# A change to a kernel

A Trainium2 kernel in raw Bass. Each change is traced through the code before it is run; then its result is given, and at the end why.

## The inputs

From the reference program:

~~~python
kernel_name = 'mk_recurrent_d1_jaxref_r4_b4a310'
~~~

The reference program's inputs, by name, type and shape:

~~~text
L0_attn_x: float32 [8, 512, 512]
L0_attn_Wq: float32 [512, 512]
L0_attn_Wk: float32 [512, 512]
L0_attn_Wv: float32 [512, 512]
L0_attn_Wo: float32 [512, 512]
L0_ffn_w_fc: float32 [2048, 512]
L0_ffn_w_proj: float32 [512, 2048]
~~~

## The kernel

This version passes the check below. Parts that the changes do not touch are left out, as marked.

~~~python
import itertools
from contextlib import ExitStack
import concourse.bass as bass
from concourse import mybir
F32 = mybir.dt.float32
I32 = mybir.dt.int32
F16 = mybir.dt.float16
BF16 = mybir.dt.bfloat16
ALU = mybir.AluOpType
ACT = mybir.ActivationFunctionType
AX_X = mybir.AxisListType.X
P = 128
NB, S, D = 8, 512, 512
H, DK = 16, 32
NF = DK // 2
F = 4 * D
NT = S // P
ND = D // P
FC = F // P
HS = P // NF
GH = P // DK
NG = H // GH
KS = 3 * DK
SPLITS = 3
KM = KS + SPLITS
HH = H // 2
LN2 = 0.6931471805599453
LOG2_CENTRE = 0.0430357
SCALE_FLOOR = 2.0 ** -7
GUESS_AFTER = 24
LSE_AFTER = {27: 0, 28: 1, 29: 2, 30: 3}
TURN_AFTER = 34
MAX_COPY_AFTER = 35
ROPE_SHRINK = 1.0 / 16
LN_EPS, BIT_EPS = 1e-5, 1e-6
MASKED = -1e30
LIFT = 1.5 * 2 ** 23
KEY_COLS = [0, 512, 1024, 896]
PROBS = 1280
ROUNDS = [r for g in range(0, H, GH) for r in [(3, h, 1) for h in range(g, g + GH)] + [(0, g, GH)]
          + [(2, h, 1) for h in range(g, g + GH)] + [(1, g, 2), (1, g + 2, 2)]]
NR = len(ROUNDS)
SHORT = [r for r in range(NR) if ROUNDS[r][0] == 0]
LONG = [r for r in range(NR) if ROUNDS[r][0] > 0]
SUM_LAG = 2
UP_BANKS = (1, 0, 2)
NUB = len(UP_BANKS)
NSB = 5
S_BANKS = 3 * (3, 4, 0, 2, 1) + (3, 0, 4, 2, 1) + (0, 3, 2, 4, 1) + 4 * (0, 2, 3, 4, 1)
def round_ahead_in_bank(r):
    return max((q for q in range(r) if S_BANKS[q] == S_BANKS[r]), default=None)
UP_END = {UP_BANKS[f % NUB]: f + 1 for f in range(FC)}
EARLY = 3
SQ_SLOTS = (0, 1, 3)
NSQ = len(SQ_SLOTS)
OUT_MATMULS = 3 * D // P
OUT_EARLY = 1
OUT_SCALED_AFTER = 3
OUT_BESIDE_SCORES = (NT - OUT_EARLY) * OUT_MATMULS
BIAS_DVE = 4
LN_STEPS = 9
LN_AHEAD = 6
LN_AFTER_HEADS = (3, 4, 5, 6)
RSTD_AFTER_HEAD = 7
N_ABS = 8
ABS_ACT = 3
DOWN_MATMULS = 2 * FC
DOWN_BANKS = (7, 5, 6)
N_HALF = 2 * (NT - 1)
SQ_SHRINK = 1.0 / 16
SQ_SPLIT_AFTER = {20: (0, 0), 22: (0, 1), 24: (1, 0), 27: (1, 1)}
DW = D + 2
DOWN_BESIDE_SCORES = (NT - 1) * DOWN_MATMULS
EXP_COLS = [sum(n * ((i + 1) * P + 412) if i else 940 for i, _, n in ROUNDS[:r + 1]) for r in range(NR)]
FIRST_LEAD = (0, 2, 11, 13, 16)
LEAD = (0, 4, 12, 17, 20)
def given_after_rounds(lead, total):
    return [lead[r] if r < NSB else lead[-1] + (total - lead[-1]) * EXP_COLS[r - NSB] // EXP_COLS[-1 - NSB] for r in range(NR)]
def round_behind(given, matmuls):
    return min(NR - 1, 1 + min(r for r in range(NR) if given[r] >= matmuls))
FIRST_GIVEN = given_after_rounds(FIRST_LEAD, DOWN_BESIDE_SCORES)
GIVEN = given_after_rounds(LEAD, OUT_BESIDE_SCORES + DOWN_BESIDE_SCORES)
FIRST_KEEP_DOWN = tuple(round_behind(FIRST_GIVEN, (h + 1) * DOWN_MATMULS // 2) for h in range(N_HALF))
KEEP_DOWN = tuple(round_behind(GIVEN, OUT_BESIDE_SCORES + (h + 1) * DOWN_MATMULS // 2) for h in range(N_HALF))
SCALED_AFTER = {round_behind(GIVEN, (t + 1 - OUT_EARLY) * OUT_MATMULS): t for t in range(OUT_EARLY, NT)}
RESIDUAL_AFTER = {r + 2 + half: (t, half) for r, t in SCALED_AFTER.items() for half in range(2)}
DOWN_BESIDE_EXP = (3, 3, 3, 3, 2, 2)
LAST_BANKS = (0, 1, 2, 3)
X_BANKS = (0, 1, 2, 3)
def program(nc, x, w_q, w_k, w_v, w_o, w_fc, w_proj, rope_cos, rope_sin, out, norm_row):
    with ExitStack() as ctx:
        def sb(name, shape, dt):
            return ctx.enter_context(nc.sbuf_tensor(name, shape, dt))
        def sem(name):
            return ctx.enter_context(nc.semaphore(name))
        qkT = sb("qkT", [P, 2, 2, ND, 2, 2, P], F16)
        voT = sb("voT", [P, 2, 2, ND, D], F16)
        fcT = sb("fcT", [P, ND, F], F16)
        proj_ones = sb("proj_ones", [P, FC, DW], F16)
        projT = proj_ones[:, :, 1:D + 1]
        stacks = sb("stacks", [P, 2, H, S], F16)
        q_stack, k_stack = stacks[:, 0], stacks[:, 1]
        arena = sb("arena", [P, 2, GH, PROBS], F32)
        probs = arena[:]
        arena_f = arena[:].rearrange("p a b c -> p (a b c)")
        hid = arena_f[:, 0:8192].bitcast(F16).rearrange("p (s f t) -> p s f t", s=2, f=FC)
        rope_prods = arena_f[:, 8192:10240].rearrange("p (k t) -> p k t", k=4)
        result = rope_prods
        xr_buf = sb("xr_buf", [P, NT, D], F32)
        x_sb = xr_buf[:]
        rope_sum = xr_buf[:].rearrange("p (a b) t -> p a b t", a=2)
        xh_buf = sb("xh_buf", [P, NT, D], F32)
        xhat = xh_buf[:]
        xT = sb("xT", [P, 2, ND, S], F16)
        rope_tab = sb("rope_tab", [P, 2, S], F32)
        mix = sb("mix", [P, 2, S], F32)
        rope_row = mix[:]
        norm_rows = mix[:, 0, :]
        tanh_sb = xr_buf[:]
        row_max = mix[:, 0, 0:NT * H].rearrange("p (i h) -> p i h", i=NT)
        max_parts = mix[:, 0, 64:160].bitcast(F16).rearrange("p (a i s h) -> p a i s h", a=2, i=NT, s=SPLITS)
        exp_bias = mix[:, 0, 160:224].rearrange("p (i h) -> p i h", i=NT)
        part_rest = mix[:, 0, 224:256].rearrange("p (i h) -> p i h", i=NT)
        ln_rest = mix[:, 0, 256:288].rearrange("p (i h) -> p i h", i=NT)
        row_sum = mix[:, 0, 352:416].rearrange("p (i h) -> p i h", i=NT)
        ln_guess, exp_guess = (mix[:, 0, 416 + 32 * k:448 + 32 * k].rearrange("p (i h) -> p i h", i=NT) for k in range(2))
        bn = mix[:, 0, 288:288 + 6 * NT].rearrange("p (t k) -> p t k", t=NT)
        maxT = mix[0:SPLITS * HH, 1, 0:S // 2].bitcast(F16)
        split_buf = sb("split_buf", [P, 2, 4, S], F16)
        squares = [xh_buf[:, k, :] for k in SQ_SLOTS]
        sq_sum = xh_buf[:, 2, :]
        sq_parts = xh_buf[:, 0, :].bitcast(F16).rearrange("p (a t) -> p a t", a=2)
        v_sb = sb("v_sb", [P, NT, D], F32)
        ctxT = sb("ctxT", [P, 2, NG, S], F16)
        gate_sum = sb("gate_sum", [P, NT, D + 1], F32)
        gate = gate_sum[:, :, 1:D + 1]
        gate_f = gate_sum[:].rearrange("p t c -> p (t c)")
        resid = sb("resid", [P, 2, D], F32)
        w_rowsum = sb("w_rowsum", [P, D], F16)
        ident16 = sb("ident16", [P, P], F16)
        ident32 = sb("ident32", [P, P], F32)
        mask_q = sb("mask_q", [P, P], BF16)
        minus16 = sb("minus16", [H * S // P, P], F16)
        ones32 = sb("ones32", [P, 1], F32)
        sq_grow = sb("sq_grow", [P, 2], F16)
        ones16 = sb("ones16", [P, P], F16)
        mean_var = sb("mean_var", [P, NT, 2], F32)
        ln = sb("ln", [P, 8, NT], F32)
# ... lines 149 to 158 left out
        raw_proj = arena_f[:, 0:8192].rearrange("p (c d) -> p c d", c=ND)
        rings = [split_buf[:].rearrange("p a (b s) t -> p (a b) s t", s=2),
                 arena_f[:, 0:2048].bitcast(F16).rearrange("p (b s t) -> p b s t", b=4, s=2)]
        rounded = [gate_f[:, 0:NT * D].rearrange("p (s c) -> p s c", s=2),
                   ctxT[:].rearrange("p a b t -> p (a b t)").bitcast(F32).rearrange("p (s c) -> p s c", s=2)]
        magnitudes = resid[:].rearrange("p a t -> p (a t)")
        banks = ctx.enter_context(nc.psum_tensor("banks", [P, 8, 512], F32))
        banks_f = banks[:].rearrange("p b c -> p (b c)")
        banks16 = banks[:].rearrange("p b c -> p (b c)").bitcast(F16).rearrange("p (b c) -> p b c", b=8)
        st_region = [banks[:, 0:3, :].rearrange("p b c -> p (b c)"), banks[:, 3:6, :].rearrange("p b c -> p (b c)")]
        w_dma = [sem(f"w_dma{i}") for i in range(6)]
        tab_dma, ones_dma = sem("tab_dma"), sem("ones_dma")
        consts = sem("consts")
        w_max_ready, w_max_all = sem("w_max_ready"), sem("w_max_all")
        w_abs_part, w_abs_dve, w_abs_ready, w_abs_all = sem("w_abs_part"), sem("w_abs_dve"), sem("w_abs_ready"), sem("w_abs_all")
        attn_scl_step, ffn_scl_step = sem("attn_scl_step"), sem("ffn_scl_step")
        w_hi_ready, w_unit_ready = sem("w_hi_ready"), sem("w_unit_ready")
        w_turned, w_kept = sem("w_turned"), sem("w_kept")
        divisors = sem("divisors")
        rowsum_ps, rowsum_kept = sem("rowsum_ps"), sem("rowsum_kept")
        x_dma, out_dma, max_dma = sem("x_dma"), sem("out_dma"), sem("max_dma")
        last_x_dma, last_ready = sem("last_x_dma"), sem("last_ready")
        first_x_dma = [sem(f"first_x_dma{t}") for t in range(NT)]
        resid_dma = [sem("resid_dma0"), sem("resid_dma1")]
        stack_dma = [sem("stack_dma0"), sem("stack_dma1")]
        bn_ready, mv_ready, ln_step = sem("bn_ready"), sem("mv_ready"), sem("ln_step")
        xhat_ready, row_dma, rows_dma = sem("xhat_ready"), sem("row_dma"), sem("rows_dma")
        xT_ps, xhi_ready, xlo_ready = sem("xT_ps"), sem("xhi_ready"), sem("xlo_ready")
        rope_row_ready = sem("rope_row_ready")
        qk_ps, rope_prod_ready, rope_sum_ready = sem("qk_ps"), sem("rope_prod_ready"), sem("rope_sum_ready")
        rot_hi_ready, rot_lo_ready = sem("rot_hi_ready"), sem("rot_lo_ready")
        v_ps, v_ready = sem("v_ps"), sem("v_ready")
        wo_ps, scaled_ready, result_ready = sem("wo_ps"), sem("scaled_ready"), sem("result_ready")
        fc_ps, gelu_ready = sem("fc_ps"), sem("gelu_ready")
        hid_hi_ready, hid_lo_ready = sem("hid_hi_ready"), sem("hid_lo_ready")
        sq_ready, sq_added, sq_split, sq_ps = sem("sq_ready"), sem("sq_added"), sem("sq_split"), sem("sq_ps")
        down_ps, down_kept = sem("down_ps"), sem("down_kept")
        s_ps, max_ready = sem("s_ps"), sem("max_ready")
        shifted, short_exp, short_summed = sem("shifted"), sem("short_exp"), sem("short_summed")
        exp_bias_dve, exp_bias_ready, sum_ready = sem("exp_bias_dve"), sem("exp_bias_ready"), sem("sum_ready")
        ln_guessed, guess_exp, lse_step, lse_split = sem("ln_guessed"), sem("guess_exp"), sem("lse_step"), sem("lse_split")
        maxT_ps, maxT_ready = sem("maxT_ps"), sem("maxT_ready")
        sums_read, ffn_step, var_ready, rstd_ready = sem("sums_read"), sem("ffn_step"), sem("var_ready"), sem("rstd_ready")
        ln_ready = sem("ln_ready")
        centred, tanh_ready, gate_ready = sem("centred"), sem("tanh_ready"), sem("gate_ready")
        st_ps, probs_ready, probs_masked, pv_ps = sem("st_ps"), sem("probs_ready"), sem("probs_masked"), sem("pv_ps")
        ctx_hi, ctx_lo = sem("ctx_hi"), sem("ctx_lo")
        S_Q, S_K, S_V, S_O, INV, EXP_SCALE, SVO = 0, 1, 2, 3, 4, 8, 9
        G_FC, G_PROJ, INV_G, DIV, INV_DIV, BIT_EPS_G, HALF_GP, MINUS_LIFT, SQ_SCALE, INV_EXP = 10, 11, 12, 13, 15, 17, 18, 19, 20, 21
        def col(c):
            return scl[:, c:c + 1]
        units = [("attn", m, o) for m in (2, 0, 1) for o in range(ND)]
        n_first = len(units)
        units += [("fc", o) for o in range(0, FC, 2)]
        units += [("proj", o, f) for o in (0, 2, 1, 3) for f in range(0, 4, 2)]
        n_tern = len(units) - n_first
        units += [("attn", 3, o) for o in range(ND)]
        n_units = len(units)
        fu = [n_first + k for k in range(n_tern)]
        ou = [n_first + n_tern + k for k in range(ND)]
        TURNS_AFTER_V = [[4], [5], [6], [7]]
        TURNS_AFTER_QK = [[8, 9], [10, 11], [], [], fu[0:2], fu[2:3], fu[3:4], fu[4:5]]
        TURNS_IN_UP = {0: fu[5:7], 1: fu[7:8], 2: fu[8:10], 3: fu[10:11], 4: fu[11:12], 6: fu[12:13], 7: fu[13:14], 8: fu[14:15], 9: fu[15:16]}
        MADE_AFTER_ROPE = [fu[0:2], fu[2:5], fu[5:8], fu[8:12]]
        MADE_AFTER_UP = {3: fu[12:13], 4: fu[13:14], 5: fu[14:15], 6: fu[15:16]}
        PROJ_SUMS_BEFORE_ROPE = [(), (0, 1, 2), (3, 4), ()]
        KEPT_BEFORE_ROPE = [[], fu[0:2], fu[2:5], []]
        KEPT_IN_UP = {0: fu[5:7], 1: fu[7:8], 2: fu[8:10], 3: fu[10:11], 4: fu[11:12], 6: fu[12:13], 7: fu[13:14], 8: fu[14:15], 9: fu[15:16]}
        OUT_TURNS_AFTER_QK = [[], ou[0:1], ou[1:2], ou[2:3], ou[3:4], [], [], []]
        OUT_KEPT_BEFORE_ROPE = [ou[0:1], ou[1:3], ou[3:4], []]
        def turn_bank(u):
            if u < 3:
                return (6, 7, 5)[u]
            if n_first <= u < n_first + n_tern:
                return 6 if u % 2 == n_first % 2 else 0 if u < n_first + 4 else 3
            return 6 + (u + 1) % 2
        def ring(u):
            return rings[u >= n_first][:, u % 4]
        def rounded_unit(u):
            return rounded[u // 2 % 2][:, u % 2, :]
        def raw_part(unit):
            if unit[0] == "fc":
                return raw_fc[:, unit[1]:unit[1] + 2, :].rearrange("p o d -> p (o d)")
            return raw_proj[:, unit[1], unit[2] * 512:(unit[2] + 2) * 512]
        block = ctx.enter_context(nc.Block())
        @block.sync
        def _(sp):
            def load_weight(raw, w, n):
                sp.dma_start(raw, w.rearrange("(c p) d -> p c d", p=P)).then_inc(w_dma[n], 16)
            for t in range(NT):
                sp.dma_start(x_sb[:, t, :], x[0].rearrange("(t p) d -> t p d", p=P)[t]).then_inc(first_x_dma[t], 16)
            load_weight(raw_attn[2], w_v, 2)
            load_weight(raw_attn[0], w_q, 0)
            load_weight(raw_attn[1], w_k, 1)
            sp.dma_start(rope_tab[:, 0, :], rope_cos).then_inc(tab_dma, 16)
            sp.dma_start(rope_tab[:, 1, :], rope_sin).then_inc(tab_dma, 16)
            load_weight(raw_fc, w_fc, 4)
            def load_resid(b, t):
                if t >= 2:
                    sp.wait_ge(result_ready, b * NT + t - 1)
                sp.dma_start(resid[:, t % 2, :], x[b].rearrange("(t p) d -> t p d", p=P)[t]).then_inc(resid_dma[t % 2], 16)
            def store_result(b):
                for t in range(NT):
                    sp.wait_ge(result_ready, b * NT + t + 1)
                    sp.dma_start(out[b].rearrange("(t p) d -> t p d", p=P)[t], result[:, t, :]).then_inc(out_dma, 16)
                    if t + 2 < NT:
                        load_resid(b, t + 2)
            def store_norms(b):
                sp.wait_ge(ln_ready, b + 1)
                for t in range(NT):
                    sp.dma_start(norm_row[t * P:(t + 1) * P], norm_c[:, t:t + 1]).then_inc(row_dma, 16)
            def spread_norms(b, first=False):
                sp.wait_ge(row_dma, b * NT * 16 + NT * 16)
                if not first:
                    sp.wait_ge(maxT_ready, 2 * b)
                sp.dma_start(norm_rows, norm_row.partition_broadcast(P)).then_inc(rows_dma, 16)
            def body(b, first=False, last=False):
                if not first:
                    load_resid(b - 1, 0)
                    load_resid(b - 1, 1)
                    if b == 1:
                        sp.wait_ge(xT_ps, 2 * NT)
                        load_weight(raw_attn[3], w_o, 3)
                for pair in range(4):
                    stack, heads = (q_stack, k_stack)[pair // 2], slice(HS * (pair % 2), HS * (pair % 2 + 1))
                    if pair == 0 and not first:
                        sp.wait_ge(st_ps, b * H)
                    if pair % 2 == 0 and first:
                        sp.wait_ge(w_unit_ready, n_first + FC // 4 * (1 + pair // 2))
                    if pair == 2 and first:
                        for row in range(KS, KM):
                            sp.dma_start(k_stack[row:row + 1, :, :], minus16[:, :]).then_inc(ones_dma, 16)
                    sp.wait_ge(rot_lo_ready, b * 8 + 2 * pair + 2)
                    order = ((0, 0, 1), (0, 1, 0))[pair // 2]
                    for third, part in enumerate(order):
                        for half in range(2):
                            row = third * DK + half * NF
                            sp.dma_start(stack[row:row + NF, heads, :], split_buf[:, pair % 2, 2 * part + half, :]
                                         ).then_inc(stack_dma[pair % 2], 16)
                def load_next():
                    sp.dma_start(x_sb, x[b + 1].rearrange("(t p) d -> p t d", p=P)).then_inc(x_dma, 16)
                if not last:
                    load_next()
                if not first:
                    store_result(b - 1)
                for half in range(2):
                    sp.wait_ge(maxT_ready, 2 * b + half + 1)
                    sp.dma_start(q_stack[KS:KM, HH * half:HH * (half + 1), :], maxT[:, :]).then_inc(max_dma, 16)
                if not last:
                    store_norms(b + 1)
                    spread_norms(b + 1)
            store_norms(0)
            spread_norms(0, first=True)
            load_weight(raw_proj, w_proj, 5)
# ... lines 313 to 315 left out
            body(NB - 1, last=True)
            sp.wait_ge(sums_read, 3 * NB)
            sp.dma_start(xhat, x[NB - 1].rearrange("(t p) d -> p t d", p=P)).then_inc(last_x_dma, 16)
            for t in range(NT):
                if t == 0:
                    sp.wait_ge(result_ready, (NB - 1) * NT + 1)
                else:
                    sp.wait_ge(last_ready, t)
                sp.dma_start(out[NB - 1].rearrange("(t p) d -> t p d", p=P)[t], result[:, t, :]).then_inc(out_dma, 16)
            sp.wait_ge(out_dma, NB * NT * 16)
        @block.tensor
        def _(pe):
# ... lines 328 to 342 left out
            def spread_largest(k, m, bank):
                pe.wait_ge(w_max_ready, k + 1)
                pe.matmul(banks[:, bank, 0:P], w_all[:, m:m + 1].broadcast_to([P, P]), ident32[:], start=True, stop=True).then_inc(w_max_all, 1)
            def add_magnitudes(m):
                pe.wait_ge(w_abs_ready, m + 1)
                pe.matmul(banks[:, 5 * m, 0:1], ones32[:].broadcast_to([P, P]), w_all[:, 4 + m:5 + m], start=True, stop=True
                          ).then_inc(w_abs_all, 1)
            def ternary_row_sums():
                pe.wait_ge(w_kept, n_first + n_tern)
                for f in range(FC):
                    mm = pe.matmul(banks[:, 6, :], ones16[:], projT[:, f, :], start=(f == 0), stop=(f == FC - 1))
                mm.then_inc(rowsum_ps, 1)
            def three_products(out_ap, hi_lo, n, key):
                for c in range(n):
                    for k, (a, r) in enumerate(((0, 0), (0, 1), (1, 0))):
                        lhs, rhs = hi_lo(a, r, c)
                        mm = pe.matmul(out_ap, lhs, rhs, start=(c == 0 and k == 0), stop=(c == n - 1 and k == 2))
                return mm
            def out_projection(b):
                for t in range(OUT_EARLY):
                    if t == 0:
                        pe.wait_ge(ctx_lo, b * NG + NG)
                    three_products(banks[:, 7 - t % 2, :],
                                   lambda a, r, c: (ctxT[:, a, c, t * P:(t + 1) * P], voT[:, 1, r, c, :]),
                                   NG, "o").then_inc(wo_ps, 1)
            def late_out_projection(b):
                for t in range(OUT_EARLY, NT):
                    if t >= 2:
                        pe.wait_ge(scaled_ready, b * NT + t - 1)
                    for c in range(NG):
                        for k, (a, r) in enumerate(((0, 0), (0, 1), (1, 0))):
                            mm = pe.matmul(banks[:, 7 - t % 2, :], ctxT[:, a, c, t * P:(t + 1) * P], voT[:, 1, r, c, :],
                                           start=(c == 0 and k == 0), stop=(c == NG - 1 and k == 2))
                            if c == NG - 1 and k == 2:
                                mm.then_inc(wo_ps, 1)
                            yield
            def turn_tokens(b, t, first=False):
                if t == 0 and not first:
                    pe.wait_ge(probs_ready, b * H - 1)
                if t == 3 and not first:
                    pe.wait_ge(probs_ready, b * H)
                pe.wait_ge(xhat_ready, b * NT + t + 1)
                for c in range(ND):
                    mm = pe.transpose(banks[:, X_BANKS[t], c * P:(c + 1) * P], xhat[:, t, c * P:(c + 1) * P], ident32[:])
                mm.then_inc(xT_ps, 1)
            def last_out_products(b, t, groups):
                for c in groups:
                    for k, (a, r) in enumerate(((0, 0), (0, 1), (1, 0))):
                        mm = pe.matmul(banks[:, LAST_BANKS[t], :], ctxT[:, a, c, t * P:(t + 1) * P], voT[:, 1, r, c, :],
                                       start=(c == 0 and k == 0), stop=(c == NG - 1 and k == 2))
                return mm
            def last_out_projection(b):
                pe.wait_ge(ctx_lo, b * NG + NG - 1)
                for t in range(NT):
                    last_out_products(b, t, range(1 if t < NT - 1 else 0, NG - 1))
                pe.wait_ge(ctx_lo, b * NG + NG)
                for t in range(NT):
                    last_out_products(b, t, range(NG - 1, NG)).then_inc(wo_ps, 1)
            def body(b, first=False, last=False):
# ... lines 402 to 426 left out
                            turn_weights(u, u + 1)
                        if first and (pair, half) == (1, 0):
                            add_magnitudes(0)
                        for u in OUT_TURNS_AFTER_QK[2 * pair + half] if b == 1 else []:
                            turn_weights(u, u + 1)
                if b == 1:
                    pe.wait_ge(w_kept, n_units)
                if not first:
                    out_projection(b - 1)
                def score_round(r):
                    i, h0, n = ROUNDS[r]
                    if S_BANKS[r] in UP_BANKS and r < NSB:
                        pe.wait_ge(sq_ready, b * FC + UP_END[S_BANKS[r]])
                    if r == 0:
                        for s in stack_dma:
                            pe.wait_ge(s, (b + 1) * 192)
                        pe.wait_ge(rope_prod_ready, b * 16 + 16)
                    ahead_in_bank = round_ahead_in_bank(r)
                    if ahead_in_bank in LONG:
                        pe.wait_ge(sum_ready, b * len(LONG) + LONG.index(ahead_in_bank) + 1)
                    if ahead_in_bank in SHORT:
                        pe.wait_ge(short_summed, b * len(SHORT) + SHORT.index(ahead_in_bank) + 1)
                    keys = (i + 1) * P
                    bank = banks[:, S_BANKS[r], 0:n * keys]
                    for k in range(n):
                        pe.matmul(bank[:, k * keys:(k + 1) * keys], q_stack[0:KS, h0 + k, i * P:(i + 1) * P],
                                  k_stack[0:KS, h0 + k, 0:keys], start=(k == 0), stop=False)
                    if n == 1:
                        diagonal, mask = bank[:, i * P:keys], mask_q[:]
                    else:
                        diagonal = bank.rearrange("p (h k) -> p h k", h=n)[:, :, i * P:keys]
                        mask = mask_q[:].unsqueeze(1).broadcast_to([P, n, P])
                    pe.matmul(diagonal, ident16[:], mask, start=False, stop=True).then_inc(s_ps, 1)
                for f in range(FC):
# ... lines 461 to 468 left out
                    for c in range(ND):
                        for part in range(2):
                            mm = pe.matmul(banks[:, UP_BANKS[f % NUB], :], fcT[:, c, f * P:(f + 1) * P], xT[:, part, c, :],
                                           start=(c == 0 and part == 0), stop=(c == ND - 1 and part == 1))
                    mm.then_inc(fc_ps, 1)
                    for u in TURNS_IN_UP.get(f, []) if first else []:
# ... lines 475 to 480 left out
                ahead = 0 if first else OUT_BESIDE_SCORES
                turned_in = (given_after[TURN_AFTER] - ahead + FC - 1) // FC
                def turn_lse(half, bank):
                    pe.wait_ge(lse_split, 2 * b + half + 1)
                    for i in range(NT):
                        mm = pe.transpose(banks16[0:SPLITS * HH, bank, i * P:(i + 1) * P],
                                          max_parts[:, half, i].rearrange("p s h -> p (s h)"), ident16[:])
                    mm.then_inc(maxT_ps, 1)
# ... lines 489 to 629 left out
        def _(act):
            def keep_weights(u):
                unit = units[u]
                act.wait_ge(w_turned, u + 1)
                if unit[0] != "attn":
                    lifted = banks[:, turn_bank(u):turn_bank(u) + 2, :].rearrange("p b c -> p (b c)")
# ... lines 636 to 642 left out
                else:
                    _, m, o = unit
                    src = banks16[:, turn_bank(u), :].rearrange("p (s c n) -> p s c n", s=2, c=ND)
                    if m >= 2:
                        mm = nc.scalar.copy(voT[:, m - 2, :, :, o * P:(o + 1) * P], src)
                    for part, half in [(p, h) for p in range(2) for h in range(2)] if m < 2 else []:
                        part_src = src[:, part].rearrange("p c (h f two) -> p c f h two", h=GH, two=2)[:, :, :, :, half]
                        dst = qkT[:, m, part, :, o // 2, half, :].rearrange("p c (f h) -> p c f h", h=HS)
                        mm = nc.scalar.copy(dst[:, :, :, GH * (o % 2):GH * (o % 2) + GH], part_src)
                mm.then_inc(w_kept, 1)
            def sum_magnitudes(m, k):
                raw = (raw_fc, raw_proj)[m].rearrange("p c d -> p (c d)")
                width = F * D // P // N_ABS
                if k == 0:
                    act.wait_ge(w_dma[4 + m], 16)
                if m or k:
                    act.wait_ge(w_abs_part, ABS_ACT * m + k)
                nc.scalar.activation(magnitudes, raw[:, k * width:(k + 1) * width], ACT.Abs,
                                     accum_out=w_part[:, N_ABS * m + k:N_ABS * m + k + 1]).then_inc(w_abs_part, 1)
            def normalise(b, t):
                act.wait_ge(ln_ready, b + 1)
                nc.scalar.activation(xhat[:, t, :], x_sb[:, t, :], ACT.Identity, scale=ln[:, 6, t:t + 1],
                                     bias=ln[:, 7, t:t + 1]).then_inc(xhat_ready, 1)
            def split_tokens(b, tiles=range(NT)):
                for t in tiles:
                    act.wait_ge(xT_ps, b * NT + t + 1)
                    nc.scalar.copy(xT[:, 0, :, t * P:(t + 1) * P],
                                   banks[:, X_BANKS[t], :].rearrange("p (c n) -> p c n", c=ND)).then_inc(xhi_ready, 1)
            for t in range(NT):
# ... lines 672 to 676 left out
                keep_weights(u)
            split_tokens(0, range(1, NT))
            def body(b, first=False, last=False):
                for t in range(NT):
                    act.wait_ge(v_ps, b * NT + t + 1)
                    nc.scalar.activation(v_sb[:, t, :], banks[:, t % 2, :], ACT.Copy, scale=norm_c[:, t:t + 1]).then_inc(v_ready, 1)
                    for u in TURNS_AFTER_V[t] if first else []:
                        keep_weights(u)
                for u in range(2 * ND, 3 * ND) if first else []:
                    keep_weights(u)
                    if u < 2 * ND + ABS_ACT:
                        sum_magnitudes(0, u - 2 * ND)
                def split_rotated(pair):
                    for half in range(2):
                        act.wait_ge(rope_sum_ready, b * 8 + 2 * pair + half + 1)
                        if half == 0 and pair >= 2:
                            act.wait_ge(stack_dma[pair % 2], b * 192 + 96)
                        nc.scalar.copy(split_buf[:, pair % 2, half, :], rope_sum[:, pair % 2, half, :]).then_inc(rot_hi_ready, 1)
                for pair in range(3):
                    for k in PROJ_SUMS_BEFORE_ROPE[pair] if first else []:
                        sum_magnitudes(1, k)
                    for n, u in enumerate(KEPT_BEFORE_ROPE[pair] if first else []):
                        keep_weights(u)
                        if pair == 2 and n == 1:
                            for k in range(5, N_ABS):
                                sum_magnitudes(1, k)
                    for u in OUT_KEPT_BEFORE_ROPE[pair] if b == 1 else []:
                        keep_weights(u)
                    split_rotated(pair)
                nc.scalar.preload_act_table(ACT.Gelu)
                def square(f):
                    act.wait_ge(hid_lo_ready, b * FC + f + 1)
                    if b == 1 and f == 0:
                        act.wait_ge(w_unit_ready, n_units)
                    if f > NSQ:
                        act.wait_ge(sq_added, b * (FC - 1) + f - NSQ)
                    dst = sq_sum[:] if f == 0 else squares[f % NSQ]
                    nc.scalar.activation(dst, banks[:, UP_BANKS[f % NUB], :], ACT.Square, scale=col(SQ_SCALE)).then_inc(sq_ready, 1)
                for f in range(FC):
                    act.wait_ge(fc_ps, b * FC + f + 1)
                    up = banks[:, UP_BANKS[f % NUB], :]
                    nc.scalar.activation(up, up, ACT.Gelu, scale=col(G_FC)).then_inc(gelu_ready, 1)
                    for u in KEPT_IN_UP.get(f, []) if first else []:
                        keep_weights(u)
                    if f == 0:
                        split_rotated(3)
                    if f >= 1:
                        square(f - 1)
                nc.scalar.preload_act_table(ACT.Exp)
                square(FC - 1)
                if first:
                    act.wait_ge(rowsum_ps, 1)
                    nc.scalar.copy(w_rowsum[:], banks[:, 6, :]).then_inc(rowsum_kept, 1)
                def exp_of_guess(half):
                    act.wait_ge(ln_guessed, 2 * b + half + 1)
                    nc.scalar.activation(exp_guess[:], ln_guess[:], ACT.Exp, scale=-1.0).then_inc(guess_exp, 1)
                for r, (i, h0, n) in enumerate(ROUNDS):
                    keys = (i + 1) * P
                    if r in SHORT:
                        act.wait_ge(shifted, b * len(SHORT) + SHORT.index(r) + 1)
                        block = banks[:, S_BANKS[r], 0:n * keys]
                        nc.scalar.activation(block, block, ACT.Exp, scale=col(EXP_SCALE)).then_inc(short_exp, 1)
                    else:
                        if r < BIAS_DVE:
                            act.wait_ge(exp_bias_dve, b * BIAS_DVE + r + 1)
                        else:
                            act.wait_ge(exp_bias_ready, b * (len(LONG) - BIAS_DVE) + LONG.index(r) - BIAS_DVE + 1)
                        for k in range(n):
                            block = banks[:, S_BANKS[r], k * keys:(k + 1) * keys]
# ... lines 746 to 752 left out
                    for h in range(N_HALF):
                        if r == kept_down[h]:
                            act.wait_ge(down_ps, b * (N_HALF + 1) + h + 1)
                            first_col, n = h % 2 * (D // 2 + 1), D // 2 + 1 - h % 2
                            if h // 2 == NT - 2:
                                first_col, n = 1 + h % 2 * D // 2, D // 2
                            nc.scalar.copy(gate_sum[:, h // 2, first_col:first_col + n], banks[:, DOWN_BANKS[h % 3], 0:n]).then_inc(down_kept, 1)
                exp_of_guess(1)
                for h in range(H):
                    g = h // GH
                    act.wait_ge(st_ps, b * H + h + 1)
                    if h % GH == 0 and g == 1 and not first:
                        act.wait_ge(out_dma, b * NT * 16)
                    if h % GH == 0 and g >= 2:
                        act.wait_ge(pv_ps, b * NG + g - 1)
                    nc.scalar.activation(probs[:, g % 2, h % GH, :], st_region[h % 2][:, 0:PROBS], ACT.Exp,
                                         scale=col(EXP_SCALE)).then_inc(probs_ready, 1)
                if not last:
                    split_tokens(b + 1)
                for t in range(NT):
                    act.wait_ge(centred, b * NT + NT)
                    act.wait_ge(ffn_step, b * 7 + 6)
                    nc.scalar.activation(tanh_sb[:, t, :], gate[:, t, :], ACT.Tanh,
                                         scale=gate_scale[:, 0, t:t + 1]).then_inc(tanh_ready, 1)
# ... lines 777 to 781 left out
        def _(dve):
            def largest(m):
                dve.wait_ge(w_dma[m], 16)
                nc.vector.tensor_reduce(w_all[:, m:m + 1], raw_attn[m].rearrange("p c d -> p (c d)"), AX_X, ALU.max,
                                        apply_absolute_value=True).then_inc(w_max_ready, 1)
            def attn_step(k, ins):
                ins.then_inc(attn_scl_step, 1)
                dve.wait_ge(attn_scl_step, k)
            def split_weights(u):
                _, m, o = units[u]
                if 4 <= u:
                    dve.wait_ge(w_turned, u - 3)
                nc.vector.tensor_scalar(ring(u)[:, 0, :], raw_attn[m][:, o, :], col(INV + m), None, ALU.mult).then_inc(w_hi_ready, 1)
                dve.wait_ge(w_hi_ready, u + 1 if u < n_first else u + 1 - n_tern)
                nc.vector.scalar_tensor_tensor(ring(u)[:, 1, :], raw_attn[m][:, o, :], col(INV + m), ring(u)[:, 0, :],
                                               ALU.mult, ALU.subtract).then_inc(w_unit_ready, 1)
            def total_magnitudes(m):
                dve.wait_ge(w_abs_part, ABS_ACT + N_ABS * m)
                if m == 0:
                    dve.wait_ge(w_abs_dve, N_ABS - ABS_ACT)
                nc.vector.tensor_reduce(w_all[:, 4 + m:5 + m], w_part[:, N_ABS * m:N_ABS * (m + 1)], AX_X, ALU.add).then_inc(w_abs_ready, 1)
            def ffn_scales(m):
                def step(k, ins):
                    ins.then_inc(ffn_scl_step, 1)
                    dve.wait_ge(ffn_scl_step, 4 * m + k)
# ... lines 807 to 818 left out
            def round_weights(u):
                k, m = u - n_first, int(units[u][0] == "proj")
                if k >= 4:
                    dve.wait_ge(w_turned, u - 3)
                nc.vector.tensor_scalar(rounded_unit(u), raw_part(units[u]), col(INV_DIV + m), LIFT,
                                        ALU.mult, ALU.add).then_inc(w_unit_ready, 1)
            def scale_of(k, m, bank, floor):
                at = 3 * k + 2 * (k == 3)
                dve.wait_ge(w_max_all, k + 1)
                attn_step(at + 1, nc.vector.tensor_reduce(col(m), banks[:, bank, 0:P], AX_X, ALU.max))
                if m == 1:
                    attn_step(at + 2, nc.vector.scalar_tensor_tensor(col(m), col(INV), floor, col(m), ALU.mult, ALU.max))
                else:
                    attn_step(at + 2, nc.vector.tensor_scalar(col(m), col(m), floor, None, ALU.max))
                attn_step(at + 3, nc.vector.reciprocal(col(INV + m), col(m)))
            def out_weights():
                largest(3)
                scale_of(3, 3, 6, 1e-30)
                attn_step(15, nc.vector.tensor_tensor(col(SVO), col(S_V), col(S_O), ALU.mult))
                nc.vector.tensor_scalar(gate_scale[:, 1, :], gate_scale[:, 0, :], col(SVO), None, ALU.mult).then_inc(ffn_step, 1)
                dve.wait_ge(ffn_step, 7)
                for u in ou:
                    split_weights(u)
            def absolute_sum(k):
                width = F * D // P // N_ABS
                nc.vector.tensor_reduce(w_part[:, k:k + 1], raw_fc.rearrange("p c d -> p (c d)")[:, k * width:(k + 1) * width],
                                        AX_X, ALU.add, apply_absolute_value=True).then_inc(w_abs_dve, 1)
# ... lines 846 to 878 left out
            def token_statistics(b, t):
                if b == 0:
                    dve.wait_ge(first_x_dma[t], 16)
                elif t == 0:
                    dve.wait_ge(x_dma, b * 16)
                nc.vector.bn_stats(bn[:, t, :], x_sb[:, t, :]).then_inc(bn_ready, 1)
            def join_statistics(b):
                dve.wait_ge(bn_ready, b * NT + NT)
                for t in range(NT):
                    nc.vector.bn_aggr(mean_var[:, t, :], bn[:, t, :]).then_inc(mv_ready, 1)
            def statistics(b):
                for t in range(NT):
                    token_statistics(b, t)
                join_statistics(b)
            def guess_of_lse(b, half):
                heads = slice(HH * half, HH * (half + 1))
                dve.wait_ge(sum_ready, b * len(LONG) + len(LONG) // 2 * (half + 1))
                dve.wait_ge(short_summed, b * len(SHORT) + len(SHORT) // 2 * (half + 1))
                dve.wait_ge(lse_split, 2 * b + half)
                nc.vector.tensor_scalar(ln_guess[:], row_sum[:, :, heads].bitcast(I32), LN2 / 2 ** 23, (LOG2_CENTRE - 127) * LN2,
                                        ALU.mult, ALU.add).then_inc(ln_guessed, 1)
            def lse_from_guess(b, half):
# ... lines 901 to 903 left out
                def step(k, ins):
                    ins.then_inc(lse_step, 1)
                    dve.wait_ge(lse_step, (2 * b + half) * 11 + k)
# ... lines 907 to 920 left out
                step(11, nc.vector.tensor_copy(parts[:, :, 1, :], part_rest[:]))
                nc.vector.tensor_tensor(parts[:, :, 2, :], part_rest[:], parts[:, :, 1, :], ALU.subtract).then_inc(lse_split, 1)
                yield
            def keep_turned_lse(b, half):
                dve.wait_ge(max_dma, b * 32 + 16 * half)
                dve.wait_ge(maxT_ps, 2 * b + half + 1)
                bank = 6 if half else DOWN_BANKS[((FIRST_GIVEN[TURN_AFTER] if b == 0 else GIVEN[TURN_AFTER] - OUT_BESIDE_SCORES) + FC - 1) // FC % 3]
                nc.vector.tensor_copy(maxT[:, :], banks16[0:SPLITS * HH, bank, 0:S]).then_inc(maxT_ready, 1)
            def scale_by_gate(b, sums, tiles, final=False):
                dve.wait_ge(rope_sum_ready, sums)
                if final:
                    dve.wait_ge(gate_ready, b * NT + NT)
                for t in tiles:
                    dve.wait_ge(wo_ps, b * NT + t + 1)
                    nc.vector.scalar_tensor_tensor(result[:, t, :], banks[:, LAST_BANKS[t] if final else 7 - t % 2, :],
                                                   gate_scale[:, 1, t:t + 1], gate[:, t, :], ALU.mult, ALU.mult).then_inc(scaled_ready, 1)
                    if final and t:
                        dve.wait_ge(last_x_dma, 16)
                        dve.wait_ge(scaled_ready, b * NT + t + 1)
                        nc.vector.tensor_tensor(result[:, t, :], result[:, t, :], xhat[:, t, :], ALU.add).then_inc(last_ready, 1)
            def normalise(b):
                dve.wait_ge(ln_ready, b + 1)
                for t in range(NT):
                    nc.vector.tensor_scalar(xhat[:, t, :], x_sb[:, t, :], ln[:, 6, t:t + 1], ln[:, 7, t:t + 1],
                                            ALU.mult, ALU.add).then_inc(xhat_ready, 1)
            def split_tokens(b, tiles=range(NT)):
                for t in tiles:
                    dve.wait_ge(xhi_ready, b * NT + t + 1)
                    tile = xT[:, :, :, t * P:(t + 1) * P]
                    nc.vector.tensor_tensor(tile[:, 1], banks[:, X_BANKS[t], :].rearrange("p (c n) -> p c n", c=ND), tile[:, 0],
                                            ALU.subtract).then_inc(xlo_ready, 1)
            def rope_rows(b):
                dve.wait_ge(rows_dma, b * 16 + 16)
                for k in (1, 0):
                    nc.vector.tensor_tensor(rope_row[:, k, :], norm_rows, rope_tab[:, k, :], ALU.mult).then_inc(rope_row_ready, 1)
            def body(b, first=False, last=False):
# ... lines 957 to 959 left out
                for pair in range(4):
# ... lines 961 to 968 left out
                    if pair >= 2:
                        dve.wait_ge(rot_lo_ready, b * 8 + 2 * (pair - 2) + 2)
                    dve.wait_ge(rope_prod_ready, b * 16 + 4 * pair + 4)
                    for half, op in enumerate((ALU.subtract, ALU.add)):
# ... lines 973 to 981 left out
                def scores_of(r):
                    i, h0, n = ROUNDS[r]
                    return banks[:, S_BANKS[r], 0:n * (i + 1) * P].rearrange("p (h k) -> p h k", h=n)
                def maxima(r):
                    i, h0, n = ROUNDS[r]
                    dve.wait_ge(s_ps, b * NR + r + 1)
                    nc.vector.tensor_reduce(row_max[:, i, h0:h0 + n], scores_of(r), AX_X, ALU.max).then_inc(max_ready, 1)
                    if 1 <= r <= BIAS_DVE:
                        bi, bh, bn_ = ROUNDS[r - 1]
                        dve.wait_ge(max_ready, b * NR + r)
                        nc.vector.tensor_scalar(exp_bias[:, bi, bh:bh + bn_], row_max[:, bi, bh:bh + bn_], col(EXP_SCALE), -1.0,
                                                ALU.mult, ALU.mult).then_inc(exp_bias_dve, 1)
                    if r in SHORT:
                        dve.wait_ge(max_ready, b * NR + r + 1)
                        nc.vector.tensor_tensor(scores_of(r), scores_of(r),
                                                row_max[:, i, h0:h0 + n].unsqueeze(2).broadcast_to([P, n, P]),
                                                ALU.subtract).then_inc(shifted, 1)
                    if r - SUM_LAG in SHORT:
                        i, h0, n = ROUNDS[r - SUM_LAG]
                        dve.wait_ge(short_exp, b * len(SHORT) + SHORT.index(r - SUM_LAG) + 1)
                        nc.vector.tensor_reduce(row_sum[:, i, h0:h0 + n], scores_of(r - SUM_LAG), AX_X, ALU.add).then_inc(short_summed, 1)
                for f in range(FC):
# ... lines 1004 to 1009 left out
                    nc.vector.scalar_tensor_tensor(hid[:, 1, f, :], up, col(INV_G), hid[:, 0, f, :],
                                                   ALU.mult, ALU.subtract).then_inc(hid_lo_ready, 1)
                    if f == OUT_SCALED_AFTER and not first:
                        scale_by_gate(b - 1, b * 8 + 8, range(OUT_EARLY))
# ... lines 1014 to 1049 left out
                def step(k, ins):
                    ins.then_inc(ffn_step, 1)
                    dve.wait_ge(ffn_step, b * n_step + k)
# ... lines 1053 to 1056 left out
                def centre(t, product):
                    nc.vector.scalar_tensor_tensor(gate[:, t, :], w_rowsum[:], neg_mean[:, t:t + 1], product, ALU.mult, ALU.add
                                                   ).then_inc(centred, 1)
# ... lines 1060 to 1066 left out
                def finish_context(g):
                    dve.wait_ge(pv_ps, b * NG + g + 1)
                    nc.vector.tensor_copy(ctxT[:, 0, g, :], banks[:, 6 + g % 2, :]).then_inc(ctx_hi, 1)
                    dve.wait_ge(ctx_hi, b * NG + g + 1)
                    nc.vector.tensor_tensor(ctxT[:, 1, g, :], banks[:, 6 + g % 2, :], ctxT[:, 0, g, :], ALU.subtract).then_inc(ctx_lo, 1)
                def finish_gate(t):
                    dve.wait_ge(tanh_ready, b * NT + t + 1)
                    nc.vector.scalar_tensor_tensor(gate[:, t, :], tanh_sb[:, t, :], 1.0, gate[:, t, :],
                                                   ALU.add, ALU.mult).then_inc(gate_ready, 1)
# ... lines 1076 to 1096 left out
        def _(pool):
# ... lines 1098 to 1114 left out
                def step(k, ins):
                    ins.then_inc(ln_step, 1)
                    pool.wait_ge(ln_step, b * LN_STEPS + 1 + k)
# ... lines 1118 to 1141 left out
            def normalise(b, first=False):
                for _ in normalise_steps(b, first):
                    pass
            def add_x(b, t):
                pool.wait_ge(resid_dma[t % 2], b * 32 + 16 * (t // 2) + 16)
                pool.wait_ge(scaled_ready, b * NT + t + 1)
                nc.gpsimd.tensor_tensor(result[:, t, :], result[:, t, :], resid[:, t % 2, :], ALU.add).then_inc(result_ready, 1)
            def add_half_of_x(b, t, half):
                cols = slice(half * D // 2, (half + 1) * D // 2)
                pool.wait_ge(resid_dma[t % 2], b * 32 + 16 * (t // 2) + 16)
                pool.wait_ge(scaled_ready, b * NT + t + 1)
                added = nc.gpsimd.tensor_tensor(result[:, t, cols], result[:, t, cols], resid[:, t % 2, cols], ALU.add)
                if half:
                    added.then_inc(result_ready, 1)
            def body(b, first=False, last=False):
                for pair in range(4):
                    for half in range(2):
                        pool.wait_ge(rot_hi_ready, b * 8 + 2 * pair + half + 1)
                        nc.gpsimd.tensor_tensor(split_buf[:, pair % 2, 2 + half, :], rope_sum[:, pair % 2, half, :],
                                                split_buf[:, pair % 2, half, :], ALU.subtract).then_inc(rot_lo_ready, 1)
                for f in range(1, FC):
                    pool.wait_ge(sq_ready, b * FC + f + 1)
                    if f >= 2:
                        pool.wait_ge(sq_added, b * (FC - 1) + f - 1)
                    nc.gpsimd.tensor_tensor(sq_sum[:], sq_sum[:], squares[f % NSQ], ALU.add).then_inc(sq_added, 1)
                    if f == OUT_SCALED_AFTER and not first:
                        for t in range(OUT_EARLY):
                            add_x(b - 1, t)
                for r in range(BIAS_DVE, NR):
                    i, h0, n = ROUNDS[r]
                    if r in LONG:
                        pool.wait_ge(max_ready, b * NR + r + 1)
                        nc.gpsimd.tensor_scalar(exp_bias[:, i, h0:h0 + n], row_max[:, i, h0:h0 + n], col(EXP_SCALE), -1.0, ALU.mult, ALU.mult
                                                ).then_inc(exp_bias_ready, 1)
                    if r in RESIDUAL_AFTER and not first:
                        add_half_of_x(b - 1, *RESIDUAL_AFTER[r])
                    if r in SQ_SPLIT_AFTER:
                        part, half = SQ_SPLIT_AFTER[r]
                        cols = slice(half * S // 2, (half + 1) * S // 2)
                        if part == 0:
                            if half == 0:
                                pool.wait_ge(sq_added, b * (FC - 1) + FC - 1)
                            nc.gpsimd.tensor_copy(sq_parts[:, 0, cols], sq_sum[:, cols]).then_inc(sq_split, 1)
                        else:
                            pool.wait_ge(sq_split, b * 4 + 2)
                            nc.gpsimd.tensor_tensor(sq_parts[:, 1, cols], sq_sum[:, cols], sq_parts[:, 0, cols], ALU.subtract).then_inc(sq_split, 1)
                steps = normalise_steps(b + 1)
                for _ in range(0 if last else LN_AHEAD):
# ... lines 1190 to 1213 left out
_INS = ["L0_attn_x", "L0_attn_Wq", "L0_attn_Wk", "L0_attn_Wv", "L0_attn_Wo", "L0_ffn_w_fc", "L0_ffn_w_proj"]
def rope_tables():
    import numpy as np
    inv_freq = np.exp(np.float32(-np.log(10000.0)) * np.arange(0, DK, 2, dtype=np.float32) / np.float32(DK))
    angle = np.arange(S, dtype=np.float32)[None, :] * np.repeat(inv_freq.astype(np.float32), HS)[:, None]
    return [np.ascontiguousarray(f(angle).astype(np.float32) * np.float32(ROPE_SHRINK)) for f in (np.cos, np.sin)]
def kernel(**inputs):
    import numpy as _np
# ... lines 1222 to 1228 left out
    for name, a in named:
        arrays[f"in_{name}_dram"] = a
        args.append(nc.dram_tensor(f"in_{name}_dram", a.shape, _mybir.dt.from_np(a.dtype), kind="ExternalInput").ap())
    args.append(nc.dram_tensor("out_0_dram", (NB, S, D), F32, kind="ExternalOutput").ap())
    args.append(nc.dram_tensor("norm_row", (S,), F32, kind="Internal").ap())
# ... lines 1234 to 1237 left out
~~~

## The check

Each version is built for the chip and then run in the instruction-level simulator with its race detector on. The run must end, and the outputs must be finite and agree with the reference within bounds. A version can fail by a data race, a semaphore race, a deadlock, NaN or inf, wrong values, a read of memory that it has not written, or a refusal by the build. The simulator fills memory that was never written with NaN and refuses most reads of bytes that still belong to an earlier tile.

## Change 1, to the kernel above

~~~diff
--- before.py
+++ after.py
@@ -28,9 +28,10 @@
 LOG2_CENTRE = 0.0430357
 SCALE_FLOOR = 2.0 ** -7
 GUESS_AFTER = 24
-LSE_AFTER = {27: 0, 28: 1, 29: 2, 30: 3}
-TURN_AFTER = 34
-MAX_COPY_AFTER = 35
+LSE_AFTER = {27: 0, 29: 1, 31: 2, 33: 3}
+TURN_AFTER = 36
+MAX_COPY_AFTER = 37
+LSE_COLS = 400
 ROPE_SHRINK = 1.0 / 16
 LN_EPS, BIT_EPS = 1e-5, 1e-6
 MASKED = -1e30
@@ -71,7 +72,8 @@
 SQ_SPLIT_AFTER = {20: (0, 0), 22: (0, 1), 24: (1, 0), 27: (1, 1)}
 DW = D + 2
 DOWN_BESIDE_SCORES = (NT - 1) * DOWN_MATMULS
-EXP_COLS = [sum(n * ((i + 1) * P + 412) if i else 940 for i, _, n in ROUNDS[:r + 1]) for r in range(NR)]
+EXP_COLS = [sum(n * ((i + 1) * P + 412) if i else 940 for i, _, n in ROUNDS[:r + 1]) + LSE_COLS * sum(q <= r for q in LSE_AFTER)
+            for r in range(NR)]
 FIRST_LEAD = (0, 2, 11, 13, 16)
 LEAD = (0, 4, 12, 17, 20)
 def given_after_rounds(lead, total):
@@ -127,6 +129,7 @@
         bn = mix[:, 0, 288:288 + 6 * NT].rearrange("p (t k) -> p t k", t=NT)
         maxT = mix[0:SPLITS * HH, 1, 0:S // 2].bitcast(F16)
         split_buf = sb("split_buf", [P, 2, 4, S], F16)
+        xh_split = xh_buf[:].rearrange("p a t -> p (a t)").bitcast(F16).rearrange("p (a b t) -> p a b t", a=2, b=4)
         squares = [xh_buf[:, k, :] for k in SQ_SLOTS]
         sq_sum = xh_buf[:, 2, :]
         sq_parts = xh_buf[:, 0, :].bitcast(F16).rearrange("p (a t) -> p a t", a=2)
@@ -180,7 +183,7 @@
         last_x_dma, last_ready = sem("last_x_dma"), sem("last_ready")
         first_x_dma = [sem(f"first_x_dma{t}") for t in range(NT)]
         resid_dma = [sem("resid_dma0"), sem("resid_dma1")]
-        stack_dma = [sem("stack_dma0"), sem("stack_dma1")]
+        stack_dma = [sem(f"stack_dma{pair}") for pair in range(4)]
         bn_ready, mv_ready, ln_step = sem("bn_ready"), sem("mv_ready"), sem("ln_step")
         xhat_ready, row_dma, rows_dma = sem("xhat_ready"), sem("row_dma"), sem("rows_dma")
         xT_ps, xhi_ready, xlo_ready = sem("xT_ps"), sem("xhi_ready"), sem("xlo_ready")
@@ -205,6 +208,8 @@
         ctx_hi, ctx_lo = sem("ctx_hi"), sem("ctx_lo")
         S_Q, S_K, S_V, S_O, INV, EXP_SCALE, SVO = 0, 1, 2, 3, 4, 8, 9
         G_FC, G_PROJ, INV_G, DIV, INV_DIV, BIT_EPS_G, HALF_GP, MINUS_LIFT, SQ_SCALE, INV_EXP = 10, 11, 12, 13, 15, 17, 18, 19, 20, 21
+        def split_pair(pair):
+            return xh_split[:, pair] if pair < 2 else split_buf[:, pair - 2]
         def col(c):
             return scl[:, c:c + 1]
         units = [("attn", m, o) for m in (2, 0, 1) for o in range(ND)]
@@ -293,8 +298,8 @@
                     for third, part in enumerate(order):
                         for half in range(2):
                             row = third * DK + half * NF
-                            sp.dma_start(stack[row:row + NF, heads, :], split_buf[:, pair % 2, 2 * part + half, :]
-                                         ).then_inc(stack_dma[pair % 2], 16)
+                            sp.dma_start(stack[row:row + NF, heads, :], split_pair(pair)[:, 2 * part + half, :]
+                                         ).then_inc(stack_dma[pair], 16)
                 def load_next():
                     sp.dma_start(x_sb, x[b + 1].rearrange("(t p) d -> p t d", p=P)).then_inc(x_dma, 16)
                 if not last:
@@ -439,7 +444,7 @@
                         pe.wait_ge(sq_ready, b * FC + UP_END[S_BANKS[r]])
                     if r == 0:
                         for s in stack_dma:
-                            pe.wait_ge(s, (b + 1) * 192)
+                            pe.wait_ge(s, (b + 1) * 96)
                         pe.wait_ge(rope_prod_ready, b * 16 + 16)
                     ahead_in_bank = round_ahead_in_bank(r)
                     if ahead_in_bank in LONG:
@@ -689,9 +694,7 @@
                 def split_rotated(pair):
                     for half in range(2):
                         act.wait_ge(rope_sum_ready, b * 8 + 2 * pair + half + 1)
-                        if half == 0 and pair >= 2:
-                            act.wait_ge(stack_dma[pair % 2], b * 192 + 96)
-                        nc.scalar.copy(split_buf[:, pair % 2, half, :], rope_sum[:, pair % 2, half, :]).then_inc(rot_hi_ready, 1)
+                        nc.scalar.copy(split_pair(pair)[:, half, :], rope_sum[:, pair % 2, half, :]).then_inc(rot_hi_ready, 1)
                 for pair in range(3):
                     for k in PROJ_SUMS_BEFORE_ROPE[pair] if first else []:
                         sum_magnitudes(1, k)
@@ -708,6 +711,8 @@
                     act.wait_ge(hid_lo_ready, b * FC + f + 1)
                     if b == 1 and f == 0:
                         act.wait_ge(w_unit_ready, n_units)
+                    if f < 2:
+                        act.wait_ge(stack_dma[1 - f], b * 96 + 96)
                     if f > NSQ:
                         act.wait_ge(sq_added, b * (FC - 1) + f - NSQ)
                     dst = sq_sum[:] if f == 0 else squares[f % NSQ]
@@ -1157,8 +1162,8 @@
                 for pair in range(4):
                     for half in range(2):
                         pool.wait_ge(rot_hi_ready, b * 8 + 2 * pair + half + 1)
-                        nc.gpsimd.tensor_tensor(split_buf[:, pair % 2, 2 + half, :], rope_sum[:, pair % 2, half, :],
-                                                split_buf[:, pair % 2, half, :], ALU.subtract).then_inc(rot_lo_ready, 1)
+                        nc.gpsimd.tensor_tensor(split_pair(pair)[:, 2 + half, :], rope_sum[:, pair % 2, half, :],
+                                                split_pair(pair)[:, half, :], ALU.subtract).then_inc(rot_lo_ready, 1)
                 for f in range(1, FC):
                     pool.wait_ge(sq_ready, b * FC + f + 1)
                     if f >= 2:
~~~

### Trace

1. The diff, in order.
 - Constants: `LSE_AFTER` goes to {27, 29, 31, 33}, `TURN_AFTER` to 36, `MAX_COPY_AFTER` to 37; `LSE_COLS` is new.
 - `EXP_COLS` gains 400 per LSE step, which moves `GIVEN`, `FIRST_GIVEN`, `KEEP_DOWN`, `SCALED_AFTER` and `RESIDUAL_AFTER`.
 - `xh_split` is a new F16 view of `xh_buf`.
 - `stack_dma` grows from two semaphores to four.
 - `split_pair` puts pairs 0 and 1 in `xh_buf`, pairs 2 and 3 in `split_buf`.
 - SP stack DMAs read `split_pair(pair)` and increment `stack_dma[pair]`; PE waits for `(b + 1) * 96` on each.
 - ACT's split loses its `stack_dma` wait; `square` gains one for f < 2; Pool's subtraction uses the new view.

2. View geometry. `xh_buf` is 4 x 512 fp32, so 4096 F16 per partition, equal to 2 x 4 x 512. Pair 0 hi (indices 0, 1) is slot 0, and its lo is slot 1. Pair 1 hi is slot 2, and its lo is slot 3. The operands are F16 SBUF on ACT, Pool and DMA, which is legal. No SBUF is added.

3. Semaphore counts. Each pair issues 3 thirds x 2 halves = 6 DMAs of 16, so 96. In b=0 PE waits for 96 on each, in b=1 for 192, in b=7 for 768. All match. A wait at the full sum cannot be met by a partial set, because the next batch's DMAs sit behind `st_ps` b*H, after PE's waits. Two more semaphores stay below the 256 on the core that the Trainium skill gives in its overview, of which some are reserved.

4. Do the squares overwrite split data that a DMA still reads? `square(0)` writes slot 2 (pair 1 hi) after `stack_dma[1] >= b*96+96`. `square(1)` writes `squares[1]` = slot 1 (pair 0 lo) after `stack_dma[0]`. `square(2)` writes slot 3, pair 1, already waited at f=0. `square(3)` writes slot 0, pair 0, waited at f=1. Pool's reads of hi precede `rot_lo_ready`, which SP waits for before its DMAs. Closed by `act.wait_ge(stack_dma[1 - f], b * 96 + 96)`.

5. Can that wait hang? The old code waited for the same two pairs earlier on ACT, in `split_rotated(2)` and `(3)`. The new waits come after `split_rotated(3)`. In b=0 SP's pair 0 needs `w_unit_ready` 12+4=16; after rope 1, `MADE_AFTER_ROPE` gives 12+5=17. No new cycle appears.

6. Is `split_buf` safe for pairs 2 and 3? Each has its own half now, so the removed reuse wait had nothing left to protect within a batch. Across batches PE waited for all four semaphores before scores, and ACT's later work follows those scores. `rings[0]` aliases `split_buf` for units below 12; ACT has kept those before the rope splits. `rope_sum` reuse still has `dve.wait_ge(rot_lo_ready, b * 8 + 2 * (pair - 2) + 2)`.

7. Does pair 0 overwrite `xhat` before PE transposes it? ACT has waited for every `xT_ps` of the batch in `split_tokens`, and `rope_sum_ready` needs the products made from xT. Closed for b=0, a middle batch and b=7. The final x DMA into `xhat` still waits for `sums_read` 3*NB.

8. What else lives in `xh_buf`? SP loads `raw_attn[3]` in b=1 after `xT_ps >= 2 * NT`, and `square(0)` in b=1 waits for `w_unit_ready` n_units before writing `sq_sum`. Both suggest that w_o sits in `xh_buf`, though its definition is left out. The question: do the batch 1 splits of pairs 0 and 1 overwrite w_o while DVE still reads it?
 ACT keeps `ou[0:1]` before `split_rotated(0)`, so w_o has landed and unit 28 has been split. Units 29 to 31 read slots 1 to 3. `out_weights` issues all four `split_weights` consecutively, and their `w_turned` waits are u-3 = 25 to 28, met by batch 0's turns. If the call precedes the first rope sum, `rope_sum_ready` b*8+1 covers all these reads, DVE being strict FIFO. The call line is left out of `body`. The lists indicate its place: ternary units made after rope 0 are kept before rope 1, while ou[0] is kept before rope 0, so it must be made without waiting on ACT's split 0. A placement after rope sum 0 would race, and no printed line shows one.

9. Does FIFO order carry an increment over earlier reads here? `keep_weights` makes four copies with one increment on the last, and PE relies on it. On DVE the rope instructions also follow the splits' own `w_hi_ready` waits, which leaves only the final unit's last read to queue order. The Trainium skill's VectorE page warns about same-engine read-after-write; this is a read followed by another engine's write, with the increment from a later, in-order instruction. It closes.

10. Turned-LSE bank. NR = 44. `EXP_COLS[31]` = 20984 + 9156 + 3*400 = 31340; `EXP_COLS[38]` = 36908 + 1600 = 38508.
 - b > 0: `GIVEN[36]` = 20 + 112*31340//38508 = 111; minus 36 is 75; (75+15)//16 = 5; bank 6, half 5's bank.
 - b = 0: 16 + 65 = 81; (81+15)//16 = 6; 6 % 3 = 0, bank 7. The old value was (76+15)//16 = 5, so this changes.
 PE's `turned_in` and DVE's `keep_turned_lse` use the same formula, so they agree.

11. Is bank 7 free at that turn? Half 3 used it. `FIRST_GIVEN` reaches 64 at r=29 (16+49=65), so ACT keeps it at round 30. PE's `score_round(36)` uses bank 2, whose round ahead is 31, and waits for its sum; ACT's round 31 follows the keep of round 30. Ordered. The next use of bank 7 comes after half 5. `score_round(42)` is in bank 3 behind short round 37, so it waits for the `short_summed` that DVE issues in round 39, after the copy at 37. Half 5 is in bank 6, already in progress, and untouched. Guards in `down` are left out.

12. LSE order. Step 3 follows round 33, the turn is at 36 and the copy at 37, so `lse_split` does not depend on PE's turn. The second guess waits for `lse_split` 2b+1. No cycle.

13. Moved dictionaries. t=1: given 12 at r=2, scaled at 3, residual at 5, 6. t=2: 22 at r=5, 25 at r=6, scaled at 7, residual at 9, 10. t=3: 35 at r=10, 38 at r=11, scaled at 12, residual at 14, 15. All residual rounds are at least BIAS_DVE = 4, so Pool visits each.

14. Weighing. No printed line gives a fault. The riskiest new access is the batch 1 write of pairs 0 and 1 over the likely home of w_o, closed by `act.wait_ge(rope_sum_ready, ...)` behind `out_weights`' contiguous splits, provided the unseen call precedes the rope. Second is the batch 0 turn bank moving to 7. The forecast is a pass, with a data race as the main alternative.

Verdict before the run: it passes the check (chance of passing: 77 in 100).

### Result

The version passed the check.

## Why change 1 passed

A near version failed with a semaphore race:

~~~text
SemaphoreRace: SP (I-97) increments semaphore 136:stack_dma1 from 96 to 112 and is not ordered after Activation (I-8883)'s wait for it >= 96, which can be met by SP (I-79) (incremented it to 16), SP (I-80) (incremented it to 32), SP (I-81) (incremented it to 48), SP (I-82) (incremented it to 64), SP (I-83) (incremented it to 80), SP (I-84) (incremented it to 96) and also by SP (I-80) (incremented it to 32), SP (I-81) (incremented it to 48), SP (I-82) (incremented it to 64), SP (I-83) (incremented it to 80), SP (I-84) (incremented it to 96) and this update: on hardware the wait may pass after either.
~~~

From that version to this one:

~~~diff
--- before.py
+++ after.py
@@ -184,5 +184,5 @@
         first_x_dma = [sem(f"first_x_dma{t}") for t in range(NT)]
         resid_dma = [sem("resid_dma0"), sem("resid_dma1")]
-        stack_dma = [sem("stack_dma0"), sem("stack_dma1")]
+        stack_dma = [sem(f"stack_dma{pair}") for pair in range(4)]
         bn_ready, mv_ready, ln_step = sem("bn_ready"), sem("mv_ready"), sem("ln_step")
         xhat_ready, row_dma, rows_dma = sem("xhat_ready"), sem("row_dma"), sem("rows_dma")
@@ -300,5 +300,5 @@
                             row = third * DK + half * NF
                             sp.dma_start(stack[row:row + NF, heads, :], split_pair(pair)[:, 2 * part + half, :]
-                                         ).then_inc(stack_dma[pair % 2], 16)
+                                         ).then_inc(stack_dma[pair], 16)
                 def load_next():
                     sp.dma_start(x_sb, x[b + 1].rearrange("(t p) d -> p t d", p=P)).then_inc(x_dma, 16)
@@ -445,5 +445,5 @@
                     if r == 0:
                         for s in stack_dma:
-                            pe.wait_ge(s, (b + 1) * 192)
+                            pe.wait_ge(s, (b + 1) * 96)
                         pe.wait_ge(rope_prod_ready, b * 16 + 16)
                     ahead_in_bank = round_ahead_in_bank(r)
@@ -713,5 +713,5 @@
                         act.wait_ge(w_unit_ready, n_units)
                     if f < 2:
-                        act.wait_ge(stack_dma[1 - f], b * 192 + 96)
+                        act.wait_ge(stack_dma[1 - f], b * 96 + 96)
                     if f > NSQ:
                         act.wait_ge(sq_added, b * (FC - 1) + f - NSQ)
~~~

The easiest place to break was ACT's moved wait. The parent kernel waited on `stack_dma[pair % 2]` inside `split_rotated(2)` and `split_rotated(3)`, ahead of their first copy, so the DMAs of pairs 2 and 3, which need `rot_lo_ready`, could not be issued before that wait had passed. The change removes it and waits in `square(f)` instead, after all four splits.

The near version kept two semaphores. `stack_dma1` took six increments from pair 1 (SP I-79 to I-84, 16 to 96) and then those of pair 3. SP I-97 raises it from 96 to 112 and is not ordered after ACT I-8883's wait for 96, which is `square(0)`'s wait on `stack_dma[1]`. Pair 3's first increment could stand in for one of pair 1's, so the wait would not show that pair 1's reads of `xh_buf` had ended. The rule comes from the message; the DMA page supports it for two DMAs in flight on one semaphore.

Here `.then_inc(stack_dma[pair], 16)` gives each pair its own semaphore and exactly 96 per batch. ACT waits for `b * 96 + 96`. The next batch's pair 1 DMAs need that batch's ACT splits, which follow the wait in ACT's queue. Harm from the near version on a chip is possible but was not run.

The trace in hindsight. The forecast was right. Step 3 decided it: 6 x 16 = 96 per pair, with the next batch held back. It argues this for PE's waits and never says that ACT's moved wait needs separate semaphores; step 4 relies on that wait for the overwrite without asking which DMAs can fill it. The placement in step 8 and the unseen guards in step 11 rested on left-out lines; the pass shows that the checker found no race there, and settles nothing about a chip.

To carry over. When a wait on a DMA semaphore shared by two groups of transfers moves past the point that released the second group, check whether the second group's increments can fill the count. If they can, the wait no longer shows that the first group has finished.
